# A change to a kernel

A Trainium2 kernel in Tile for eight cores. Each change is traced through the code before it is run; then its result is given, and at the end why.

## The inputs

From the reference program:

~~~python
kernel_name = 'mk_adaln_d1_jaxref_r4_11f3d8'
~~~

The reference program's inputs, by name, type and shape, before any split over the cores:

~~~text
L0_attn_hidden_states: bfloat16 [4, 1024, 512]
L0_attn_q_w: bfloat16 [512, 512]
L0_attn_q_b: bfloat16 [512]
L0_attn_k_w: bfloat16 [32, 512]
L0_attn_k_b: bfloat16 [32]
L0_attn_v_w: bfloat16 [32, 512]
L0_attn_v_b: bfloat16 [32]
L0_attn_o_w: bfloat16 [512, 512]
L0_attn_o_b: bfloat16 [512]
L0_ffn_SU_ug: bfloat16 [512]
L0_ffn_SU_dp: bfloat16 [2048]
L0_ffn_Wscale_ug: bfloat16 [4096]
L0_ffn_Wscale_dp: bfloat16 [512]
L0_ffn_W_up: bfloat16 [2048, 512]
L0_ffn_W_gate: bfloat16 [2048, 512]
L0_ffn_W_down: bfloat16 [512, 2048]
L0_c: bfloat16 [4, 512]
L0_wmod: bfloat16 [512, 3072]
~~~

## The kernel

This version passes the check below.

~~~python
import math
from contextlib import ExitStack
from itertools import chain, islice
import ml_dtypes
import numpy as np
import concourse.bass as bass
from concourse import mybir
from concourse.libnrt import ArmIdentity
from concourse.replica_groups import get_dma_mask_from_physical
BF = mybir.dt.bfloat16
F32 = mybir.dt.float32
AF = mybir.ActivationFunctionType
OP = mybir.AluOpType
AX = mybir.AxisListType
def input_shard_spec():
    ab = ("core_a", "core_b")
    abh = ("core_a", "core_b", "hbm")
    return {
        "L0_attn_hidden_states": (ab, None, None),
        "L0_wmod": (None, abh),
        "L0_ffn_W_up": (abh, None),
        "L0_ffn_W_gate": (abh, None),
        "L0_ffn_W_down": (abh, None),
    }
def _had(n):
    h = np.array([[1.0]])
    while h.shape[0] < n:
        h = np.block([[h, h], [h, -h]])
    return h
def _consts():
    ident = np.eye(128)
    h128 = _had(128)
    a4 = np.zeros((128, 128))
    h4 = _had(4)
    for i in range(32):
        for c in range(4):
            for c2 in range(4):
                a4[i * 4 + c, c2 * 32 + i] = h4[c, c2]
    a16 = np.zeros((128, 128))
    h16 = _had(16)
    for d in range(8):
        for c in range(16):
            for c2 in range(16):
                a16[d * 16 + c, c2 * 8 + d] = h16[c, c2]
    k = np.arange(128)
    tri = (k[:, None] <= k[None, :]).astype(np.float64)
    return np.concatenate([ident, h128, a4, a16, tri], axis=1).astype(ml_dtypes.bfloat16)
def _flags():
    f = np.zeros((2, 128, 4))
    for p in range(2):
        for s in range(4):
            f[p, :, s] = 1.0 if (s % 2 == 1) == (p == 0) else 0.0
    return f.astype(ml_dtypes.bfloat16)
PLACE = {ArmIdentity(k, n=128).logical: ArmIdentity(k, n=128).pa for k in range(128)}
def _route(arm, rank):
    to = PLACE[arm.logical - arm.logical % 8 + rank]
    return to, get_dma_mask_from_physical(arm.pa.phys, to.phys)
def _arrivals(arm):
    first = arm.logical - arm.logical % 8
    return sum(bin(get_dma_mask_from_physical(PLACE[first + r].phys, PLACE[first].phys)).count("1") for r in range(1, 8))
RC_MIN, RC_MAX = 1e-30, 1e20
OWN = ([0, 3, 4, 7], [1, 2, 5, 6])
def kernel(tc, ins, outs):
    nc = tc.nc
    x_in = ins["L0_attn_hidden_states"]
    out = outs[0]
    pid = nc.partition_id()
    par = pid % 2
    cst_d = nc.inline_tensor(_consts(), name="cst_tab")
    flg_d = nc.inline_tensor(_flags(), name="flg_tab")
    with (
        ExitStack() as stack,
        tc.sbuf_pool(name="w", bufs=1) as P,
        tc.sbuf_pool(name="work", bufs=2) as W,
        tc.psum_pool(name="pS", bufs=2) as PS,
        tc.psum_pool(name="pA", bufs=1) as PA,
        tc.psum_pool(name="pM", bufs=3) as PM,
    ):
        slow = []
        def mm(name, dtype=F32, shape=None):
            if slow:
                return PS.tile(shape or [128, 512], dtype, name=name, tag="ps")
            return PM.tile(shape or [128, 512], dtype, name=name, tag="mm")
        cst = P.tile([128, 640], BF, name="cst")
        ident = cst[:, 0:128]
        h128 = cst[:, 128:256]
        a4 = cst[:, 256:384]
        a16 = cst[:, 384:512]
        tri = cst[:, 512:640]
        crow = P.tile([4, 512], BF, name="crow")
        wm = P.tile([128, 4, 384], BF, name="wm")
        xo = P.tile([128, 4, 512], BF, name="xo")
        kvw = P.tile([64, 512], BF, name="kvw")
        qw = P.tile([128, 4, 512], BF, name="qw", tag="t4")
        NR = 65
        rows = P.tile([NR, 128], BF, name="rows")
        vbr = P.tile([1, 32], BF, name="vbr")
        flg = P.tile([128, 4], BF, name="flg")
        raw = P.tile([128, 3, 8, 128], BF, name="raw", tag="t6")
        ow = P.tile([128, 4, 512], BF, name="ow")
        modx = P.tile([128, 8, 8], F32, name="modx")
        wug = [P.tile([128, 8, 2, 4, 128], BF, name=f"wug{h}") for h in range(2)]
        wdn = P.tile([128, 8, 16, 64], BF, name="wdn")
        gat = [P.tile([128, 8, 512], BF, name=f"gat{s}") for s in range(3)]
        gat3 = [P.tile([128, 8, 256], BF, name=f"gat3{c}") for c in range(2)]
        kTt = [P.tile([128, 512], BF, name=f"kT{t}") for t in range(2)]
        vxt = [P.tile([128, 4, 33], BF, name=f"vx{t}") for t in range(2)]
        cc = stack.enter_context(tc.collective(
            replica_groups=[list(range(8))],
            shared_outs=[modx[:], wug[0][:], wug[1][:], wdn[:], kTt[1][:], vxt[1][:]]
            + [g[:] for g in gat + gat3], sems=10))
        stack.enter_context(tc.manual_schedule(engines={
            mybir.EngineType.PE, mybir.EngineType.Activation, mybir.EngineType.DVE,
            mybir.EngineType.Pool, mybir.EngineType.SP}))
        ones = P.tile([128, 128], BF, name="ones")
        nc.vector.memset(ones[:], 1.0)
        warm = P.tile([128, 8], F32, name="warm")
        nc.scalar.activation(warm[:], ones[:, 0:8], AF.Tanh)
        mine_mod = P.tile([128, 8, 8], F32, name="mine_mod")
        nc.vector.memset(mine_mod[:], 0.0)
        vm = P.tile([128, 4, 33], BF, name="vm")
        nc.vector.memset(vxt[0][:, :, 32:33], 1.0)
        mhalf = P.tile([128, 4], F32, name="mhalf")
        nc.vector.memset(mhalf[:], -0.5)
        own_t = [par, 3 - par, par + 4, 7 - par]
        nc.sync.dma_start(out=crow[:], in_=ins["L0_c"][:, :])
        nc.sync.dma_start(out=cst[:], in_=cst_d[:, :])
        for s in range(4):
            nc.sync.dma_start(out=xo[:, s, :], in_=x_in[0, bass.ds(own_t[s] * 128, 128), :])
        nc.sync.dma_start(out=wm[:], in_=ins["L0_wmod"].rearrange("(k p) n -> p k n", p=128))
        nc.sync.dma_start(out=qw[:], in_=ins["L0_attn_q_w"].rearrange("(k p) n -> p k n", p=128))
        nc.sync.dma_start(out=kvw[0:32, :], in_=ins["L0_attn_k_w"][:, :])
        nc.sync.dma_start(out=kvw[32:64, :], in_=ins["L0_attn_v_w"][:, :])
        def raw_src(n):
            return ins[n][:, :].flatten().rearrange("(g q p) -> q g p", q=128, p=128)
        r0 = 0
        for n, k in (("L0_attn_q_b", 4), ("L0_ffn_SU_ug", 4), ("L0_ffn_SU_dp", 16), ("L0_attn_o_b", 4),
                     ("L0_ffn_Wscale_dp", 4), ("L0_ffn_Wscale_ug", 32)):
            q = nc.sync if k == 32 or n == "L0_ffn_SU_dp" else nc.gpsimd
            q.dma_start(out=rows[r0:r0 + k, :], in_=ins[n].rearrange("(c p) -> c p", p=128))
            r0 += k
        kb_row = ins["L0_attn_k_b"].rearrange("(o n) -> o n", o=1)
        nc.gpsimd.dma_start(out=rows[64:65, :].rearrange("o (g n) -> o g n", g=4),
                            in_=kb_row.unsqueeze(1).to_broadcast([1, 4, 32]))
        nc.sync.dma_start(out=vbr[:], in_=ins["L0_attn_v_b"].rearrange("(o n) -> o n", o=1))
        for h in range(2):
            for i, n in enumerate(("L0_ffn_W_up", "L0_ffn_W_gate")):
                nc.sync.dma_start(out=raw[:, i, 4 * h:4 * h + 4, :], in_=raw_src(n)[:, 4 * h:4 * h + 4, :])
        nc.sync.dma_start(out=raw[:, 2, :, :], in_=raw_src("L0_ffn_W_down"))
        nc.sync.dma_start(out=ow[:], in_=ins["L0_attn_o_w"].rearrange("(k p) n -> p k n", p=128))
        nc.sync.dma_start(out=flg[:], in_=flg_d[bass.ds(par, 1), :, :].rearrange("o p f -> p (o f)"))
        class LN:
            def __init__(self, n):
                self.n = n
                self.mv = W.tile([128, 4, 2], F32, name="mv", bufs=3)
                self.rs = W.tile([128, 4], F32, name="rs", bufs=3)
                self.nm = W.tile([128, 4], F32, name="nm", bufs=3)
            def stat(self, i, src):
                st = W.tile([128, 6], F32, name="st", bufs=4)
                nc.vector.bn_stats(st[:], src)
                nc.vector.bn_aggr(self.mv[:, i, :], st[:])
            def root(self, a, b):
                ve = W.tile([128, 4], F32, name="ve", bufs=3)
                nc.vector.tensor_scalar(ve[:, a:b], self.mv[:, a:b, 1], 1e-5, 0.0, OP.add, OP.add)
                nc.gpsimd.tensor_tensor(out=self.rs[:, a:b], in0=ve[:, a:b], in1=mhalf[:, a:b], op=OP.pow)
            def neg(self, a, b):
                nc.vector.scalar_tensor_tensor(self.nm[:, a:b], self.mv[:, a:b, 0], -1.0, self.rs[:, a:b],
                                               OP.mult, OP.mult)
            def act(self, i, dst, src):
                nc.scalar.activation(dst, src, AF.Identity, bias=self.nm[:, i:i + 1], scale=self.rs[:, i:i + 1])
            def pool(self, i, dst, src):
                nc.gpsimd.tensor_scalar(dst, src, self.mv[:, i, 0:1], self.rs[:, i:i + 1], OP.subtract, OP.mult)
            def dve(self, i, dst, src):
                nc.vector.tensor_scalar(dst, src, self.mv[:, i, 0:1], self.rs[:, i:i + 1], OP.subtract, OP.mult)
        def heat(n):
            dum = mm("dum")
            for _ in range(n):
                nc.tensor.matmul(dum[:], ones[:], cst[:, 0:512], start=True, stop=True)
        mine_dn = P.tile([128, 16, 64], BF, name="mine_dn")
        mine_ug = [P.tile([128, 2, 4, 128], BF, name=f"mine_ug{h}") for h in range(2)]
        def prep_ug(h):
            p1s, s1s = [], []
            for i in range(2):
                p1 = mm("p1", shape=[128, 4, 128])
                for g in range(4):
                    nc.tensor.matmul(p1[:, g, :], raw[:, i, 4 * h + g, :], a4, start=True, stop=True)
                p1s.append(p1)
            yield
            for p1 in p1s:
                s1 = W.tile([128, 4, 4, 32], BF, name="s1")
                nc.vector.tensor_copy(out=s1[:].rearrange("p c g i -> p g c i"),
                                      in_=p1[:].rearrange("p g (c i) -> p g c i", c=4))
                s1s.append(s1)
            yield
            for i in range(2):
                p2 = mm("p2", shape=[128, 4, 128])
                nc.tensor.matmul(p2[:], h128, s1s[i][:], start=True, stop=True)
                nc.vector.tensor_tensor(out=mine_ug[h][:, i, :, :], in0=p2[:],
                                        in1=sus[:, 0:4].unsqueeze(2).to_broadcast([128, 4, 128]), op=OP.mult)
                if i == 0:
                    yield
            inc = cc.remote_dma_broadcast_einops(
                wug[h][:].rearrange("p r a c n -> p r (a c n)"), mine_ug[h][:].rearrange("p a c n -> p (a c n)"),
                remote_sem=cc.sems[1 + h], repeat="R p f -> S p R f")
            cc.wait_inc(cc.sems[1 + h], inc, acquire=[wug[h][:]])
            yield
        def prep_dn():
            s1s = []
            for g4 in range(2):
                p1 = mm("p1", shape=[128, 4, 128])
                for g in range(4):
                    nc.tensor.matmul(p1[:, g, :], raw[:, 2, 4 * g4 + g, :], a16, start=True, stop=True)
                s1 = W.tile([128, 4, 128], BF, name="s1")
                nc.vector.tensor_copy(out=s1[:], in_=p1[:])
                s1s.append(s1)
                yield
            for g4 in range(2):
                p3 = mm("p3", shape=[128, 4, 16, 8])
                nc.tensor.matmul(p3[:], h128, s1s[g4][:], start=True, stop=True)
                nc.vector.tensor_tensor(
                    out=mine_dn[:].rearrange("p c (g d) -> p g c d", d=8)[:, 4 * g4:4 * g4 + 4, :, :],
                    in0=p3[:],
                    in1=sus[:, 4:20].unsqueeze(1).unsqueeze(3).to_broadcast([128, 4, 16, 8]), op=OP.mult)
                if g4 == 0:
                    yield
            inc = cc.remote_dma_broadcast_einops(
                wdn[:].rearrange("p r c n -> p r (c n)"), mine_dn[:].rearrange("p c n -> p (c n)"),
                remote_sem=cc.sems[3], repeat="R p f -> S p R f")
            cc.wait_inc(cc.sems[3], inc, acquire=[wdn[:]])
            yield
        qT = P.tile([128, 4, 512], BF, name="qT")
        def xn_t(ss, pts=None):
            pts = pts or [PS.tile([128, 2, 512], BF, name="pth", tag="ps") for _ in range(2)]
            for s in ss:
                for c in range(4):
                    nc.tensor.transpose(pts[c // 2][:, c % 2, 128 * s:128 * s + 128],
                                        xn[:, s, 128 * c:128 * c + 128], ident)
            return pts
        def h_evac(pts, act, c0, c1):
            for ch in range(4):
                dst, src = hT[:, ch, c0:c1], pts[ch // 2][:, ch % 2, c0:c1]
                if (ch < 2) == act:
                    if act:
                        nc.scalar.activation(dst, src, AF.Identity, bias=modc[:, SA + ch:SA + ch + 1],
                                             scale=modc[:, CA + ch:CA + ch + 1])
                    else:
                        nc.vector.tensor_scalar(dst, src, modc[:, CA + ch:CA + ch + 1],
                                                modc[:, SA + ch:SA + ch + 1], OP.mult, OP.add)
        def k_proj():
            pkk = PA.tile([128, 512], F32, name="pkk", tag="pa")
            for c0 in (0, 256):
                cs = slice(c0, c0 + 256)
                for k in range(4):
                    nc.tensor.matmul(pkk[:, cs], kwT[:, k, :, :], hT[:, k, cs], start=(k == 0), stop=(k == 3))
                nc.vector.tensor_scalar(kTt[0][:, cs], pkk[:, cs], cols[:, KB:KB + 1], 0.0, OP.add, OP.add)
                yield
        def to_sibling(sem, pairs):
            for arm in tc.SwitchCoreId([mybir.EngineType.Pool], n=128):
                to, mask = _route(arm, arm.logical % 8 ^ 1)
                for d, a in pairs:
                    cc.remote_dma(d, a, remote_sem=cc.sems[sem], pid=to.pnc, routing_id=to.rid, dma_engine_mask=mask)
                inc = len(pairs) * bin(mask).count("1")
            return inc
        def v_proj():
            pv = mm("pv", shape=[128, 4, 32])
            for s in range(4):
                for k in range(4):
                    nc.tensor.matmul(pv[:, s, :], hT[:, k, 128 * s:128 * s + 128], vwT[:, k, :],
                                     start=(k == 0), stop=(k == 3))
            nc.vector.tensor_tensor(out=vxt[0][:, :, 0:32], in0=pv[:],
                                    in1=vbb[:].unsqueeze(1).to_broadcast([128, 4, 32]), op=OP.add)
        def q_slot(s, share):
            c0 = 128 * s
            pqs = [mm("pq", shape=[128, 2, 128]) for _ in range(2)]
            for f in range(4):
                for k in range(4):
                    nc.tensor.matmul(pqs[f % 2][:, f // 2, :], qwT[:, k, 128 * f:128 * f + 128], hT[:, k, c0:c0 + 128],
                                     start=(k == 0), stop=(k == 3))
            for f in range(4):
                dst, src = qT[:, f, c0:c0 + 128], pqs[f % 2][:, f // 2, :]
                if share and f % 2 == 0:
                    nc.scalar.activation(dst, src, AF.Identity, bias=cols[:, f:f + 1], scale=1.0)
                else:
                    nc.vector.tensor_scalar(dst, src, cols[:, f:f + 1], 0.0, OP.add, OP.add)
        def q_two():
            for f in range(4):
                pq = mm("pq", shape=[128, 256])
                for k in range(4):
                    nc.tensor.matmul(pq[:], qwT[:, k, 128 * f:128 * f + 128], hT[:, k, 256:512],
                                     start=(k == 0), stop=(k == 3))
                nc.vector.tensor_scalar(qT[:, f, 256:512], pq[:], cols[:, f:f + 1], 0.0, OP.add, OP.add)
                yield
        gob = P.tile([128, 512], BF, name="gob")
        gb = P.tile([128, 512], F32, name="gb")
        woT = P.tile([128, 4, 512], BF, name="woT", tag="t4")
        xr = P.tile([128, 4, 512], BF, name="xr")
        def row_bcast(e, dst):
            dgs = []
            for o in range(4):
                dg = W.tile([128, 128], BF, name="dg", bufs=4)
                nc.gpsimd.tensor_scalar(dg[:], ident, brow[:, e, o:o + 1], 0.0, OP.mult, OP.add)
                dgs.append(dg)
            yield
            pb = mm("pb")
            for o in range(4):
                nc.tensor.matmul(pb[:, 128 * o:128 * o + 128], ones[:], dgs[o][:], start=True, stop=True)
            nc.vector.tensor_copy(out=dst[:], in_=pb[:])
            yield
        def xr_steps():
            for s in range(4):
                nc.gpsimd.tensor_tensor(out=xr[:, s, :], in0=xo[:, s, :], in1=gob[:], op=OP.add)
                yield
        def wo_steps():
            for o in range(4):
                nc.gpsimd.tensor_scalar(ow[:, o, :], ow[:, o, :], gates[:, 0, o:o + 1], 0.0, OP.mult, OP.add)
            yield
            for k in range(4):
                pt = mm("pto", BF, [128, 1024])
                for o in range(4):
                    nc.tensor.transpose(pt[:, 128 * o:128 * o + 128], ow[:, o, 128 * k:128 * k + 128], ident)
                nc.vector.tensor_copy(out=woT[:, k, :], in_=pt[:, 0:512])
                yield
        gates = P.tile([128, 2, 4], F32, name="gates")
        sgh = P.tile([128, 16], F32, name="sgh")
        wprod = P.tile([128, 16], F32, name="wprod")
        brow = P.tile([128, 2, 4], F32, name="brow")
        modc = P.tile([128, 24], F32, name="modc")
        SA, CA, GA, SB, CB, GB = (4 * v for v in range(6))
        QB, SUG, SDP, OB, WSD, WSU, WSG, KB = 0, 4, 8, 24, 28, 32, 48, 64
        pcT = mm("pcT", BF, [128, 4, 4])
        for k in range(4):
            nc.tensor.transpose(pcT[:, k, :], crow[:, 128 * k:128 * k + 128], ident[0:4, 0:4])
        cth = P.tile([128, 4, 4], F32, name="cth")
        nc.scalar.activation(cth[:], pcT[:], AF.Tanh, scale=0.5)
        csT = P.tile([128, 4, 4, 2], BF, name="csT")
        nc.vector.scalar_tensor_tensor(csT[:], cth[:].unsqueeze(3).to_broadcast([128, 4, 4, 2]), 1.0,
                                       pcT[:].unsqueeze(3).to_broadcast([128, 4, 4, 2]), OP.add, OP.mult)
        heat(8)
        xn = P.tile([128, 4, 512], BF, name="xn", tag="t8a")
        hT = P.tile([128, 4, 512], BF, name="hT", tag="t8b")
        lo = LN(4)
        lo.stat(0, xo[:, 0, :])
        lo.stat(1, xo[:, 1, :])
        lo.root(0, 2)
        lo.stat(2, xo[:, 2, :])
        pmod = mm("pmod", shape=[128, 3, 8])
        for j in range(3):
            for k in range(4):
                nc.tensor.matmul(pmod[:, j, :], wm[:, k, 128 * j:128 * j + 128], csT[:, k, :, :],
                                 start=(k == 0), stop=(k == 3))
        lo.stat(3, xo[:, 3, :])
        nc.vector.tensor_scalar(mine_mod[:, :, 0:3], pmod[:].rearrange("p j s -> p s j"), 0.5, 0.0, OP.mult, OP.add)
        lo.root(2, 4)
        inc = cc.remote_dma_broadcast_einops(modx[:], mine_mod[:], remote_sem=cc.sems[0],
                                             rearrange="R p S f -> S p R f")
        cc.wait_inc(cc.sems[0], inc, acquire=[modx[:]])
        lo.dve(0, xn[:, 0, :], xo[:, 0, :])
        lo.dve(1, xn[:, 1, :], xo[:, 1, :])
        lo.dve(2, xn[:, 2, :], xo[:, 2, :])
        lo.dve(3, xn[:, 3, :], xo[:, 3, :])
        qwT = P.tile([128, 4, 512], BF, name="qwT")
        kwT = P.tile([128, 4, 4, 32], BF, name="kwT")
        vwT = P.tile([128, 4, 32], BF, name="vwT")
        def qw_t(k, act):
            pt = mm("ptq", BF, [128, 1024])
            for o in range(4):
                nc.tensor.transpose(pt[:, 128 * o:128 * o + 128], qw[:, o, 128 * k:128 * k + 128], ident)
            if act:
                nc.scalar.copy(qwT[:, k, :], pt[:, 0:512])
            else:
                nc.vector.tensor_copy(out=qwT[:, k, :], in_=pt[:, 0:512])
        heat(3)
        prow = mm("prow", BF, [128, 1024])
        nc.tensor.transpose(prow[:, 0:NR], rows[:], ident[0:NR, 0:NR])
        cols = P.tile([128, NR], F32, name="cols")
        pvb = PA.tile([128, 32], F32, name="pvb", tag="pa")
        nc.tensor.matmul(pvb[:], ones[0:1, :], vbr[:], start=True, stop=True)
        vbb = P.tile([128, 32], F32, name="vbb")
        nc.vector.tensor_copy(out=cols[:], in_=prow[:, 0:NR])
        nc.vector.tensor_copy(out=vbb[:], in_=pvb[:])
        qw_t(0, True)
        pts = xn_t(range(0, 2))
        qw_t(1, True)
        pk = mm("pk", BF, [128, 1024])
        for k in range(4):
            nc.tensor.transpose(pk[:, 64 * k:64 * k + 64], kvw[:, 128 * k:128 * k + 128], ident[0:64, 0:64])
        pkv = pk[:, 0:256].rearrange("p (k t f) -> p k t f", k=4, t=2)
        nc.scalar.copy(kwT[:], pkv[:, :, 0, :].unsqueeze(2).to_broadcast([128, 4, 4, 32]))
        nc.scalar.copy(vwT[:], pkv[:, :, 1, :])
        xn_t(range(2, 4), pts)
        nc.vector.tensor_copy(out=modc[:].rearrange("p (r j) -> p r j", j=3), in_=modx[:, :, 0:3])
        for v in (CA, CB):
            nc.vector.tensor_scalar(modc[:, v:v + 4], modc[:, v:v + 4], 1.0, 0.0, OP.add, OP.add)
        sus = P.tile([128, 20], F32, name="sus")
        nc.vector.tensor_scalar(sus[:, 0:4], cols[:, SUG:SUG + 4], 1.0 / math.sqrt(512.0), 0.0, OP.mult, OP.add)
        nc.vector.tensor_scalar(sus[:, 4:20], cols[:, SDP:SDP + 16], 1.0 / math.sqrt(2048.0), 0.0, OP.mult, OP.add)
        for c in (0, 256):
            h_evac(pts, True, c, c + 256)
            h_evac(pts, False, c, c + 256)
        qw_t(2, False)
        qw_t(3, False)
        kp = k_proj()
        next(kp)
        G = nc.gpsimd
        for e, v in enumerate((GA, GB)):
            sg = W.tile([128, 4], F32, name="sg4")
            G.tensor_scalar(sg[:], modc[:, v:v + 4], 0.0, 0.0, OP.is_ge, OP.add)
            mg = W.tile([128, 4], F32, name="mg4")
            G.tensor_scalar(mg[:], modc[:, v:v + 4], 0.25, 0.0, OP.max, OP.add)
            ml = W.tile([128, 4], F32, name="ml4")
            G.tensor_scalar(ml[:], modc[:, v:v + 4], -0.25, 0.0, OP.min, OP.add)
            G.tensor_tensor(out=mg[:], in0=mg[:], in1=ml[:], op=OP.subtract)
            G.tensor_tensor(out=mg[:], in0=mg[:], in1=sg[:], op=OP.mult)
            G.tensor_tensor(out=gates[:, e, :], in0=mg[:], in1=ml[:], op=OP.add)
        G.tensor_tensor(out=brow[:, 0, :], in0=gates[:, 0, :], in1=cols[:, OB:OB + 4], op=OP.mult)
        G.tensor_tensor(out=brow[:, 1, :], in0=gates[:, 1, :], in1=cols[:, WSD:WSD + 4], op=OP.mult)
        ug0, ug1, pdn, wo = prep_ug(0), prep_ug(1), prep_dn(), wo_steps()
        ro, rb, xrs = row_bcast(0, gob), row_bcast(1, gb), xr_steps()
        next(ro)
        q_slot(0, True)
        next(kp)
        cc.wait_inc(cc.sems[8], to_sibling(8, [(kTt[1][:], kTt[0][:])]), acquire=[kTt[1][:]])
        next(wo)
        v_proj()
        cc.wait_inc(cc.sems[9], to_sibling(9, [(vxt[1][:], vxt[0][:])]), acquire=[vxt[1][:]])
        q2 = q_two()
        qTs = P.tile([128, 4, 384], BF, name="qTs")
        def swap(a, b):
            for h in (0, 64):
                nc.sync.dma_start(out=qTs[h:h + 64, :, a - 128:b - 128], in_=qT[64 - h:128 - h, :, a:b])
        def q_one():
            q_slot(1, False)
            swap(128, 256)
            yield
        def vms():
            nc.gpsimd.tensor_tensor(out=vm[:], in0=vxt[1][:],
                                    in1=flg[:].unsqueeze(2).to_broadcast([128, 4, 33]), op=OP.mult)
            nc.vector.tensor_scalar(sgh[:], cols[:, WSG:WSG + 16], 0.5, 0.0, OP.mult, OP.add)
            nc.vector.tensor_tensor(out=wprod[:], in0=sgh[:], in1=cols[:, WSU:WSU + 16], op=OP.mult)
            yield
        scale = 1.0 / math.sqrt(32.0)
        t8a = P.tile([128, 2, 4, 512], BF, name="t8a", tag="t8a")
        attn = t8a[:, 0, :, :]
        xn2 = t8a[:, 1, :, :]
        x1 = P.tile([128, 4, 512], BF, name="x1")
        units = [(0, gp, kind, 0) for kind in "ot" for gp in range(2)]
        for s in range(1, 4):
            for gp in range(2):
                units += [(s, gp, "o", s), (s, gp, "t", s)] + [(s, gp, w, j) for j in range(s) for w in "ot"]
        n = len(units)
        avs = {2: [0], 3: [1], 4: [2, 3]}
        for i in range(4, n, 2):
            avs[i + 2] = [i + 1, i]
        avo = [e for i in sorted(avs) for e in avs[i]]
        avpos = {}
        for s in range(4):
            for gp in range(2):
                es = [e for e in avo if units[e][:2] == (s, gp)]
                for e in es:
                    avpos[e] = (e == es[0], e == es[-1])
        ps_of, pt_of, pa_of = {}, {}, {}
        rcs = P.tile([128, 8, 8, 1], F32, name="rcs")
        def qk4(a):
            for i in (a, a + 1):
                ps_of[i] = PS.tile([128, 2, 4, 128], F32, name="ps", tag="ps")
            for i in (a, a + 1):
                s, gp, kind, j = units[i]
                t, kc = int(kind == "t"), 128 * j
                for u in range(2):
                    if s == 0 or i == a:
                        r, q = 64 * gp + 32 * u, qT[:, :, 128 * s:128 * s + 128]
                    else:
                        r, q = 64 * (1 - gp) + 32 * u, qTs[:, :, 128 * (s - 1):128 * s]
                    nc.tensor.matmul(ps_of[i][:, u, :, :], kTt[t][r:r + 32, kc:kc + 128], q[r:r + 32],
                                     start=True, stop=True)
        def ex(i):
            s, gp, kind, j = units[i]
            pT = W.tile([128, 8, 128], BF, name="pT", bufs=5)
            nc.scalar.activation(pT[:], ps_of.pop(i)[:].rearrange("p u f q -> p (u f) q"), AF.Exp, scale=scale)
            if kind == "o" and j == s:
                nc.gpsimd.affine_select(out=pT[:], in_=pT[:], pattern=[[0, 8], [1, 128]], compare_op=OP.is_ge,
                                        fill=0.0, base=0, channel_multiplier=-1)
            pt_of[i] = pT
        def av(i):
            s, gp, kind, j = units[i]
            first, last = avpos[i]
            if first:
                if (s, gp) == (0, 1):
                    pa_of[s, gp] = mm("pa2", shape=[128, 8, 33])
                else:
                    pa_of[s, gp] = PA.tile([128, 8, 33], F32, name="pa", tag="pa")
            pa, pT = pa_of[s, gp], pt_of.pop(i)
            v = vxt[0][:, j, :] if kind == "o" else (vm[:, j, :] if j == s else vxt[1][:, j, :])
            for e in range(8):
                nc.tensor.matmul(pa[:, e, :], pT[:, e, :], v, start=(first and e == 0), stop=(last and e == 7),
                                 skip_group_check=True)
            if last:
                rc = rcs[:, 2 * s + gp, :, :]
                nc.vector.reciprocal(rc, pa[:, :, 32:33])
                for u in range(2):
                    nc.vector.tensor_tensor(
                        out=attn[:, s, :].rearrange("p (f g d) -> p g f d", g=4, d=32)[:, 2 * gp + u],
                        in0=pa[:, 4 * u:4 * u + 4, 0:32],
                        in1=rc[:, 4 * u:4 * u + 4, :].to_broadcast([128, 4, 32]), op=OP.mult)
        good = P.tile([1, 1], mybir.dt.int32, name="good")
        def range_check():
            ge = P.tile([128, 64], F32, name="ge")
            rcf = rcs[:].rearrange("p a b o -> p (a b o)")
            nc.vector.tensor_scalar(ge[:], rcf, RC_MIN, 0.0, OP.is_ge, OP.add)
            nc.vector.scalar_tensor_tensor(ge[:], rcf, RC_MAX, ge[:], OP.is_le, OP.mult)
            cnt = P.tile([128, 1], F32, name="cnt")
            nc.vector.tensor_reduce(out=cnt[:], in_=ge[:], axis=AX.X, op=OP.add)
            cntb = P.tile([128, 1], BF, name="cntb")
            nc.vector.tensor_copy(out=cntb[:], in_=cnt[:])
            yield
            pc = mm("pc")
            nc.tensor.matmul(pc[0:1, 0:1], cntb[:], ones[:, 0:1], start=True, stop=True)
            nc.vector.tensor_copy(out=good[:], in_=pc[0:1, 0:1])
            yield
        def slow_attention():
            cau = P.tile([128, 128], F32, name="cau")
            nc.gpsimd.tensor_scalar(cau[:], ones[:], 0.0, 0.0, OP.mult, OP.add)
            nc.gpsimd.affine_select(out=cau[:], in_=cau[:], pattern=[[-1, 128]], compare_op=OP.is_ge, fill=-1e30,
                                    base=0, channel_multiplier=1)
            flb = P.tile([128, 4], F32, name="flb")
            nc.vector.tensor_scalar(flb[:], flg[:], -1.0, 1e30, OP.add, OP.mult)
            for s in range(4):
                n = 128 * (s + 1)
                for h in range(16):
                    f, r = h // 4, 32 * (h % 4)
                    sc = P.tile([128, 2, 512], F32, name="sc", tag="t6")
                    for t in range(2):
                        px = mm("px")
                        nc.tensor.matmul(px[:, 0:n], qT[r:r + 32, f, 128 * s:128 * s + 128],
                                         kTt[t][r:r + 32, 0:n], start=True, stop=True)
                        if s:
                            nc.vector.tensor_copy(out=sc[:, t, 0:n - 128], in_=px[:, 0:n - 128])
                        if t == 0:
                            nc.vector.tensor_tensor(out=sc[:, 0, n - 128:n], in0=px[:, n - 128:n], in1=cau[:], op=OP.add)
                        else:
                            nc.vector.tensor_scalar(sc[:, 1, n - 128:n], px[:, n - 128:n], flb[:, s:s + 1], 0.0,
                                                    OP.add, OP.add)
                    mx = W.tile([128, 1], F32, name="mx")
                    nc.vector.tensor_reduce(out=mx[:], in_=sc[:, :, 0:n], axis=AX.XY, op=OP.max)
                    nc.vector.tensor_scalar(mx[:], mx[:], -scale, 0.0, OP.mult, OP.add)
                    pq = W.tile([128, 2, 512], BF, name="pq2", bufs=1)
                    nc.scalar.activation(pq[:, :, 0:n], sc[:, :, 0:n], AF.Exp, bias=mx[:], scale=scale)
                    pt = mm("ptx", BF, [128, 8, 128])
                    for j in range(s + 1):
                        for t in range(2):
                            nc.tensor.transpose(pt[:, 4 * t + j, :], pq[:, t, 128 * j:128 * j + 128], ident)
                    pT = W.tile([128, 8, 128], BF, name="pT", bufs=5)
                    for t in range(2):
                        nc.vector.tensor_copy(out=pT[:, 4 * t:4 * t + s + 1, :], in_=pt[:, 4 * t:4 * t + s + 1, :])
                    pa = mm("pax")
                    for j in range(s + 1):
                        for t in range(2):
                            nc.tensor.matmul(pa[:, 0:33], pT[:, 4 * t + j, :], vxt[t][:, j, :],
                                             start=(j == 0 and t == 0), stop=(j == s and t == 1))
                    rx = W.tile([128, 1], F32, name="rx")
                    nc.vector.reciprocal(rx[:], pa[:, 32:33])
                    nc.vector.tensor_scalar(attn[:, s, 32 * h:32 * h + 32], pa[:, 0:32], rx[:], 0.0, OP.mult, OP.add)
        h2Ta = P.tile([128, 2, 4, 256], BF, name="h2Ta")
        def o_steps(s):
            pt = mm("pta", BF, [128, 1024])
            for k in range(4):
                nc.tensor.transpose(pt[:, 128 * k:128 * k + 128], attn[:, s, 128 * k:128 * k + 128], ident)
            aT = W.tile([128, 4, 128], BF, name="aT")
            nc.vector.tensor_copy(out=aT[:].rearrange("p k q -> p (k q)"), in_=pt[:, 0:512])
            yield
            po = mm("po")
            for k in range(4):
                nc.tensor.matmul(po[:], aT[:, k, :], woT[:, k, :], start=(k == 0), stop=(k == 3))
            nc.vector.tensor_tensor(out=x1[:, s, :], in0=po[:], in1=xr[:, s, :], op=OP.add)
            l = LN(1)
            l.stat(0, x1[:, s, :])
            l.root(0, 1)
            yield
            l.dve(0, xn2[:, s, :], x1[:, s, :])
            yield
            pt = mm("pt2", BF, [128, 4, 128])
            for k in range(4):
                nc.tensor.transpose(pt[:, k, :], xn2[:, s, 128 * k:128 * k + 128], ident)
            yield
            for k in range(4):
                nc.vector.tensor_scalar(h2Ta[:, s // 2, k, 128 * (s % 2):128 * (s % 2) + 128], pt[:, k, :],
                                        modc[:, CB + k:CB + k + 1], modc[:, SB + k:SB + k + 1], OP.mult, OP.add)
            yield
        gTa_of, late = [], []
        def gta(half, m, c0, c1):
            if not gTa_of:
                gTa_of.append(P.tile([128, 2, 16, 256], BF, name="gTa"))
            return gTa_of[0][:, half, m, c0:c1]
        def up_steps(half, c0=0, c1=256, ms=range(16)):
            n = c1 - c0
            for mi in ms:
                r, hf = mi % 8, mi // 8
                m = 2 * r + hf
                if late and mi % 5 < 2:
                    pf = PS.tile([128, 2, n], F32, name="pfs", tag="ps")
                else:
                    pf = mm("pf", shape=[128, 2, n])
                for a in (1, 0):
                    for k in range(4):
                        nc.tensor.matmul(pf[:, a, :], wug[hf][:, r, a, k, :], h2Ta[:, half, k, c0:c1],
                                         start=(k == 0), stop=(k == 3))
                th = W.tile([128, n], F32, name="th", bufs=3)
                nc.scalar.activation(th[:], pf[:, 1, :], AF.Tanh, scale=sgh[:, m:m + 1])
                z = W.tile([128, n], BF, name="z", bufs=3)
                nc.vector.scalar_tensor_tensor(z[:], th[:], 1.0, pf[:, 1, :], OP.add, OP.mult)
                nc.vector.scalar_tensor_tensor(gta(half, m, c0, c1), pf[:, 0, :], wprod[:, m:m + 1], z[:],
                                               OP.mult, OP.mult)
                yield
        pd_of = {}
        def down(s):
            if not slow:
                pd_of[s] = mm("pd")
            for c in range(16):
                nc.tensor.matmul(pd_of[s][:], gta(s // 2, c, 128 * (s % 2), 128 * (s % 2) + 128), wdn[:, :, c, :],
                                 start=(c == 0), stop=(c == 15))
        def final(s):
            fin = gat[s][:, 0, :]
            nc.vector.tensor_tensor(out=fin, in0=pd_of[s][:], in1=gb[:], op=OP.mult)
            nc.vector.tensor_tensor(out=fin, in0=fin, in1=x1[:, s, :], op=OP.add)
        def store(dst, s, a, b):
            for p in range(2):
                t = OWN[p][s]
                nc.sync.dma_start(
                    out=out[:, 128 * t:128 * t + 128, a:b].rearrange("b p d -> p b d"),
                    in_=dst[:].rearrange("q (b t) d -> q t b d", t=2)[:, p, :, :])
        def gather(sem, parts):
            for arm in tc.SwitchCoreId([mybir.EngineType.Pool, mybir.EngineType.SP], n=128):
                rank = arm.logical % 8
                if rank:
                    to, mask = _route(arm, 0)
                    for dst, *_ in parts:
                        cc.remote_dma(dst[:, rank, :], dst[:, 0, :], remote_sem=cc.sems[sem], pid=to.pnc,
                                      routing_id=to.rid, dma_engine_mask=mask)
                else:
                    cc.wait_inc(cc.sems[sem], len(parts) * _arrivals(arm), acquire=[p[0][:, 1:8, :] for p in parts])
                    for part in parts:
                        store(*part)
        osteps = [o_steps(s) for s in range(4)]
        ups = chain(*[up_steps(0, c, c + 128, range(m, m + 8)) for m in (0, 8) for c in (0, 128)],
                    up_steps(1, 0, 128))
        o = osteps
        vmg = vms()
        q1 = q_one()
        q1 = q_one()
        plan = {
            0: [q1, ro], 1: [ug0], 2: [vmg, ug0, wo], 3: [wo, xrs], 4: [wo, ug0], 5: [wo, ug0],
            6: [o[0], q2], 7: [q2, o[0]], 8: [q2, q2, o[0]], 9: [o[0], o[0]], 10: [ug1, xrs], 11: [ug1],
            12: [ug1], 13: [o[1]], 14: [ug1], 15: [o[1], xrs], 16: [o[1]], 17: [o[1], o[1]], 19: [pdn], 21: [pdn, xrs],
            22: [pdn], 23: [pdn],
            25: [o[2]], 27: [o[2], rb], 28: [o[2]], 29: [o[2], o[2]], 30: [rb],
        }
        RATE = {i: 2.4 for i in range(10, n, 2)}
        RATE[10] = 1.5
        done = 0
        def fill(rate):
            nonlocal done
            fill.acc += rate
            while fill.acc >= 1:
                done += next(ups, 1) is None
                fill.acc -= 1
        fill.acc = 0.0
        qk4(0)
        for i in range(0, n, 2):
            ex(i)
            ex(i + 1)
            for e in avs.get(i, []):
                av(e)
            for g in plan.get(i, []):
                next(g, None)
            fill(RATE.get(i, 0))
            if i + 2 < n:
                qk4(i + 2)
            for e in avs.get(i + 1, []):
                av(e)
            for g in plan.get(i + 1, []):
                next(g, None)
            if i == 8:
                swap(256, 512)
        for e in avs[n]:
            av(e)
        fill(2)
        next(osteps[3])
        while done < 32:
            fill(1)
        late.append(True)
        fast = done - 32
        next(osteps[3])
        rchk = range_check()
        next(rchk)
        E = mybir.EngineType
        branchers = (E.PE, E.Activation, E.DVE, E.Pool)
        next(osteps[3])
        down(0)
        next(rchk)
        next(osteps[3])
        next(osteps[3])
        down(1)
        ok = nc.values_load(good[0:1, 0:1], engines=branchers, min_val=0, max_val=8192,
                            skip_runtime_bounds_check_because="a count of at most 8192 rows; only compared, not an offset")
        with tc.If(ok < 8192, preferred_fallthrough_block=True):
            slow.append(True)
            slow_attention()
            for s in range(4):
                for _ in o_steps(s):
                    pass
            for _ in chain(up_steps(0), islice(up_steps(1, 0, 128), fast)):
                pass
            down(0)
            down(1)
            slow.clear()
        final(0)
        final(1)
        gather(4, [(gat[0], 0, 0, 512), (gat[1], 1, 0, 512)])
        for _ in ups:
            pass
        down(2)
        final(2)
        gather(5, [(gat[2], 2, 0, 512)])
        for _ in up_steps(1, 128, 256):
            pass
        for h in range(2):
            pd = PS.tile([128, 256], F32, name="pdh", tag="ps")
            for c in range(16):
                nc.tensor.matmul(pd[:], gta(1, c, 128, 256), wdn[:, 4 * h:4 * h + 4, c, :],
                                 start=(c == 0), stop=(c == 15))
            fin = gat3[h][:, 0, :]
            nc.vector.tensor_tensor(out=fin, in0=pd[:], in1=gb[:, 256 * h:256 * h + 256], op=OP.mult)
            nc.vector.tensor_tensor(out=fin, in0=fin, in1=x1[:, 3, 256 * h:256 * h + 256], op=OP.add)
            gather(6 + h, [(gat3[h], 3, 256 * h, 256 * h + 256)])
~~~

## The check

Each version is built for the chip and then run in the instruction-level simulator with its race detector on. The run must end, and the outputs must be finite and agree with the reference within bounds. A version can fail by a data race, a semaphore race, a deadlock, NaN or inf, wrong values, a read of memory that it has not written, or a refusal by the build. The simulator fills memory that was never written with NaN and refuses most reads of bytes that still belong to an earlier tile. Tile gives a tile its slot at its first write; tiles of one tag take their slots in the order in which the code first writes them, while other ready work may be reordered; a deadlock over slots is found when the kernel is built. The race detector takes semaphore waits and drains, with what follows from them, as order. Queue order serves between TensorE's matmuls and transposes, except in the row-tile case below; on another engine it does not order a compute instruction's write after an earlier compute instruction's read, whatever the distance. It also counts as data races, when nothing orders them, two engines on one PSUM bank and 32-partition quadrant, reads included; two matmuls from different row tiles of one tiling mode into one bank and quadrant; and two Pool instructions in which different Q7 cores both read or both write the same 16 partitions, the cores being counted from each operand's start partition. A wait on an engine's compute instruction covers its earlier compute instructions. Most reads of SBUF or PSUM bytes last written under another tensor's name are refused, padding included.

## Change 1, to the kernel above

~~~diff
--- before.py
+++ after.py
@@ -74,12 +74,17 @@
         tc.sbuf_pool(name="work", bufs=2) as W,
         tc.psum_pool(name="pS", bufs=2) as PS,
         tc.psum_pool(name="pA", bufs=1) as PA,
-        tc.psum_pool(name="pM", bufs=3) as PM,
+        tc.psum_pool(name="pM", bufs=2) as PM,
+        tc.psum_pool(name="pX", bufs=1) as PX,
     ):
-        slow = []
+        slow, third = [], [True, 0]
         def mm(name, dtype=F32, shape=None):
             if slow:
                 return PS.tile(shape or [128, 512], dtype, name=name, tag="ps")
+            if third[0]:
+                third[1] += 1
+                if third[1] % 3 == 0:
+                    return PX.tile(shape or [128, 512], dtype, name=name, tag="mx")
             return PM.tile(shape or [128, 512], dtype, name=name, tag="mm")
         cst = P.tile([128, 640], BF, name="cst")
         ident = cst[:, 0:128]
@@ -424,13 +429,13 @@
         v_proj()
         cc.wait_inc(cc.sems[9], to_sibling(9, [(vxt[1][:], vxt[0][:])]), acquire=[vxt[1][:]])
         q2 = q_two()
-        qTs = P.tile([128, 4, 384], BF, name="qTs")
-        def swap(a, b):
+        qTs = P.tile([128, 4, 256], BF, name="qTs")
+        def swap():
             for h in (0, 64):
-                nc.sync.dma_start(out=qTs[h:h + 64, :, a - 128:b - 128], in_=qT[64 - h:128 - h, :, a:b])
+                nc.sync.dma_start(out=qTs[h:h + 64, :, :], in_=qT[64 - h:128 - h, :, 256:512])
+            yield
         def q_one():
             q_slot(1, False)
-            swap(128, 256)
             yield
         def vms():
             nc.gpsimd.tensor_tensor(out=vm[:], in0=vxt[1][:],
@@ -444,13 +449,14 @@
         xn2 = t8a[:, 1, :, :]
         x1 = P.tile([128, 4, 512], BF, name="x1")
         units = [(0, gp, kind, 0) for kind in "ot" for gp in range(2)]
-        for s in range(1, 4):
+        units += [(1, gp, kind, j) for j in range(2) for kind in "ot" for gp in range(2)]
+        for s in range(2, 4):
             for gp in range(2):
                 units += [(s, gp, "o", s), (s, gp, "t", s)] + [(s, gp, w, j) for j in range(s) for w in "ot"]
         n = len(units)
-        avs = {2: [0], 3: [1], 4: [2, 3]}
-        for i in range(4, n, 2):
-            avs[i + 2] = [i + 1, i]
+        avs = {2: [0], 3: [1]}
+        for i in range(2, n, 2):
+            avs[i + 2] = [i, i + 1] if i < 12 else [i + 1, i]
         avo = [e for i in sorted(avs) for e in avs[i]]
         avpos = {}
         for s in range(4):
@@ -467,10 +473,10 @@
                 s, gp, kind, j = units[i]
                 t, kc = int(kind == "t"), 128 * j
                 for u in range(2):
-                    if s == 0 or i == a:
+                    if s < 2 or i == a:
                         r, q = 64 * gp + 32 * u, qT[:, :, 128 * s:128 * s + 128]
                     else:
-                        r, q = 64 * (1 - gp) + 32 * u, qTs[:, :, 128 * (s - 1):128 * s]
+                        r, q = 64 * (1 - gp) + 32 * u, qTs[:, :, 128 * (s - 2):128 * (s - 1)]
                     nc.tensor.matmul(ps_of[i][:, u, :, :], kTt[t][r:r + 32, kc:kc + 128], q[r:r + 32],
                                      start=True, stop=True)
         def ex(i):
@@ -485,8 +491,9 @@
             s, gp, kind, j = units[i]
             first, last = avpos[i]
             if first:
-                if (s, gp) == (0, 1):
-                    pa_of[s, gp] = mm("pa2", shape=[128, 8, 33])
+                if s < 2 and gp:
+                    third[0] = False
+                    pa_of[s, gp] = PX.tile([128, 8, 33], F32, name="pa2", tag="mx")
                 else:
                     pa_of[s, gp] = PA.tile([128, 8, 33], F32, name="pa", tag="pa")
             pa, pT = pa_of[s, gp], pt_of.pop(i)
@@ -495,6 +502,7 @@
                 nc.tensor.matmul(pa[:, e, :], pT[:, e, :], v, start=(first and e == 0), stop=(last and e == 7),
                                  skip_group_check=True)
             if last:
+                third[0] |= (s, gp) == (1, 1)
                 rc = rcs[:, 2 * s + gp, :, :]
                 nc.vector.reciprocal(rc, pa[:, :, 32:33])
                 for u in range(2):
@@ -614,7 +622,7 @@
         pd_of = {}
         def down(s):
             if not slow:
-                pd_of[s] = mm("pd")
+                pd_of[s] = mm("pd") if s else PA.tile([128, 512], F32, name="pd0", tag="pa")
             for c in range(16):
                 nc.tensor.matmul(pd_of[s][:], gta(s // 2, c, 128 * (s % 2), 128 * (s % 2) + 128), wdn[:, :, c, :],
                                  start=(c == 0), stop=(c == 15))
@@ -641,21 +649,17 @@
                     for part in parts:
                         store(*part)
         osteps = [o_steps(s) for s in range(4)]
-        ups = chain(*[up_steps(0, c, c + 128, range(m, m + 8)) for m in (0, 8) for c in (0, 128)],
-                    up_steps(1, 0, 128))
+        ups = chain(up_steps(0, 0, 128), up_steps(0, 128, 256), up_steps(1, 0, 128))
         o = osteps
         vmg = vms()
-        q1 = q_one()
-        q1 = q_one()
+        q1, sw = q_one(), swap()
         plan = {
-            0: [q1, ro], 1: [ug0], 2: [vmg, ug0, wo], 3: [wo, xrs], 4: [wo, ug0], 5: [wo, ug0],
-            6: [o[0], q2], 7: [q2, o[0]], 8: [q2, q2, o[0]], 9: [o[0], o[0]], 10: [ug1, xrs], 11: [ug1],
-            12: [ug1], 13: [o[1]], 14: [ug1], 15: [o[1], xrs], 16: [o[1]], 17: [o[1], o[1]], 19: [pdn], 21: [pdn, xrs],
-            22: [pdn], 23: [pdn],
-            25: [o[2]], 27: [o[2], rb], 28: [o[2]], 29: [o[2], o[2]], 30: [rb],
+            0: [q1, ro], 1: [ug0], 2: [vmg, ug0, wo], 3: [wo, ug0, xrs], 4: [wo], 5: [ug0, wo], 6: [o[0], q2],
+            7: [q2, o[0]], 8: [q2], 9: [q2, sw, ug1, xrs], 10: [o[0], ug1], 11: [o[0], o[0], ug1], 13: [ug1],
+            14: [o[1], xrs], 15: [o[1]], 18: [o[1]], 19: [o[1]], 20: [o[1], xrs], 21: [pdn], 23: [pdn], 25: [o[2]],
+            26: [pdn], 27: [o[2]], 29: [pdn], 30: [o[2]], 31: [o[2], o[2]], 33: [rb], 35: [rb],
         }
-        RATE = {i: 2.4 for i in range(10, n, 2)}
-        RATE[10] = 1.5
+        RATE = {i: 2.4 for i in range(12, n, 2)}
         done = 0
         def fill(rate):
             nonlocal done
@@ -679,27 +683,27 @@
                 av(e)
             for g in plan.get(i + 1, []):
                 next(g, None)
-            if i == 8:
-                swap(256, 512)
         for e in avs[n]:
             av(e)
-        fill(2)
-        next(osteps[3])
         while done < 32:
             fill(1)
         late.append(True)
-        fast = done - 32
-        next(osteps[3])
         rchk = range_check()
-        next(rchk)
         E = mybir.EngineType
         branchers = (E.PE, E.Activation, E.DVE, E.Pool)
-        next(osteps[3])
+        o3 = osteps[3]
+        next(rchk)
+        fill(1)
+        next(o3)
         down(0)
         next(rchk)
-        next(osteps[3])
-        next(osteps[3])
+        next(o3)
+        fill(2)
+        next(o3)
         down(1)
+        next(o3)
+        next(o3)
+        fast = done - 32
         ok = nc.values_load(good[0:1, 0:1], engines=branchers, min_val=0, max_val=8192,
                             skip_runtime_bounds_check_because="a count of at most 8192 rows; only compared, not an offset")
         with tc.If(ok < 8192, preferred_fallthrough_block=True):
~~~

### Trace

1. The hunks, in order.
 - Pools: `pM` drops from 3 to 2 buffers and `pX` (1 buffer, tag "mx") is added. While `third[0]` is set, `mm` sends every third call to it.
 - `qTs` shrinks to [128,4,256]. `swap` becomes a one-step generator over columns 256:512, and `q_one` no longer swaps.
 - `units`: s=1 is reordered as j, kind, gp. `avs` changes to match.
 - `qk4`: the direct `qT` branch covers s<2, and the `qTs` index uses s-2.
 - `av`: gp=1 of s=0 and s=1 takes `PX` and clears `third[0]`. The last of (1,1) sets it again.
 - `down(0)` takes tag "pa".
 - `ups`, `plan`, `RATE`, and the tail with `fast` are reordered.

2. PSUM space. A `ps` tile [128,2,4,128] fp32 is 4096 bytes, so 2 banks; two buffers take 4. PA 1 + PM 2 + PX 1 gives 8 of 8. An "mx" tile is at most 512 fp32 or 1024 bf16, 2 KiB. The 256-wide `up_steps(0)` runs only under `slow`, in PS. The banks fit exactly.

3. Units by hand. 0..3 are s=0. 4..7 are s=1 j=0 (o0, o1, t0, t1), and 8..11 are j=1. 12..17 and 18..23 are s=2; 24..31 and 32..39 are s=3, so n=40. `avs`: 2:[0], 3:[1], 4:[2,3], 6:[4,5], 8:[6,7], 10:[8,9], 12:[10,11], 14:[13,12], up to 40:[39,38]. Every unit is consumed once, and `avs[n]` exists. At most four `pT` are live against five buffers.

4. `qk4` rows. Pair (4,5) has gp 0 and 1: rows 0,32 and 64,96 of `qT` and of the four-times-repeated K. Each `[u]` is 512 fp32, its own bank, so the four row tiles write four banks. Pair (12,13) has gp 0 twice: unit 13 reads `qTs` rows 64,96, columns 0:128, which hold `qT` rows 0..63, columns 256:384. For s=3 the columns are 128:256, from 384:512. The indexing agrees with the new `swap`.

5. Is `qTs` written in time? `q2` runs at plan 6, 7, 8, 9, so its fourth f is done at 9, and `sw` follows it in that list. `qk4(12)` is issued at i=10. The write precedes the first read in program order, and Tile adds the wait for the DMA. s=1 columns of `qT` come from `q1` at plan 0, ahead of `qk4(4)` at i=2.

6. Accumulation in PA and PX. (0,0) and (1,0) use PA; (0,1) and (1,1) use PX. Interleaved groups therefore sit in different banks. Does `start` only on e=0 suffice? The Trainium skill's PSUM page says a first matmul clears the bits over the whole bank and quadrants, so e=1..7 overwrite clear columns and later units add. (1,0) starts at i=6, after (0,0) ended at i=4. (2,0) starts at 14, after av(10) at 12.

7. Can the single PX slot deadlock? Counting `mm` calls: pcT 1, dum 2, pmod 3 (PX), dum 4, prow 5, ptq 6 (PX), ptq 7, pk 8, ptq 9 (PX), ptq 10, pq 11, pq 12 (PX), pv 13, `q_one` 14 and 15 (PX), pb 16, p1 17 and p1 18 (PX). Call 18 is held from plan 1 until `ug0`'s copies at plan 2. av(1) writes PX at 3, after those DVE copies are issued; nothing ahead of them on DVE needs a later matmul. Call 19 is pto, in PM. From av(1) until av(11), `mm` uses PM alone, so no foreign tile falls between the two `pa2`. The second `pa2` (i=6) waits only for the (0,1) normalisation issued at i=4.

8. With two PM slots, is a pair of held tiles ever met by a third request? `ug1` at plan 9 takes both slots with its p1s. Next come `xrs`, av(8), av(9) and o[0]'s third step, `l.dve`; none calls `mm`. Then `ug1` at plan 10 issues both copies. `pt2` of o[1] is held from 19 to 20: only av and ex lie between. o[0] and o[2] run their fourth and fifth steps together at 11 and 31. This closes.

9. Generator counts. ug0: 1,2,3,5. wo: one early, then 2,3,4,5. ug1: 9,10,11,13. pdn: 21,23,26,29. o[0]: 6,7,10,11,11. o[1]: 14,15,18,19,20. o[2]: 25,27,30,31,31. xrs: 3,9,14,20, each ahead of its `po`. rb: 33,35. All complete. attn s=1 is finished at i=12, before plan 14; s=2 at i=24, before plan 25.

10. Fill. From i=12 at 2.4 a trip, done runs 2, 4, 7, 9, about 12 at i=20, 16 at i=24, 19 at i=26, 31 at i=36, 33 at i=38. Does item 17 read an unwritten `h2Ta`? It needs s=1, written at plan 20; it is issued at i=26. Item 33 needs s=2, written at plan 31; it is issued at i=38. `wug[1]` is first used at the ninth item, i=18, after its wait at plan 13.

11. Tail. All eight `rcs` groups exist before `rchk`. fill(1) and fill(2) bring done to 36, so `fast`=4, taken after the last fill, and the slow path redoes exactly those items. `pd0` takes PA after (3,1), and nothing in the If takes PA: slow `mm` is PS. `pd` of s=1 holds one slot over the If; only `pt2` follows before `final(1)`. `o3` gets five steps, ending before the If, so `h2Ta` for s=3 is ready for the last `up_steps`.

12. Unread `dum` tiles: could a reused bank meet another row tile? A following K=128 matmul is the same row tile, and `pk` with K=64 would be another tiling mode than the 128-row `dum`. The race rule names row tiles of one tiling mode, so this does not trip it.

13. Weighing. No fault was found. The riskiest new access is `pa2` in the lone "mx" slot, closed by the `s1` copies at plan 2 and by `third[0] = False`. Next is `ug1` filling both PM slots, closed by plan 10 ahead of any other `mm`. The forecast is a pass, with slot ordering in the builder as the residual doubt.

Verdict before the run: it passes the check (chance of passing: 87 in 100).

### Result

The version passed the check.

## Why change 1 passed

A near version deadlocked:

~~~text
concourse.bass_interp.DeadlockException: Deadlock detected!
Tile pf_2031 (needed by I-2032, InstMatmult from kernel.py::613) is waiting for a slot of tag 'mx' of pool 'pX' (bufs=1); all of that tag's slots are held by pd_1996.
If the tiles on a line above must be live at the same time, raise bufs= for their tag or give some of them another tag.
Core 0, ins I-2033, InstMatmult from kernel.py::613 deadlocked waiting for instruction I-2032, InstMatmult from kernel.py::613 to start in instruction I-2033
Core 0, ins I-2034, InstMatmult from kernel.py::613 deadlocked waiting for instruction I-2033, InstMatmult from kernel.py::613 to start in instruction I-2034
[cut]
~~~

From that version to this one:

~~~diff
--- before.py
+++ after.py
@@ -623,5 +623,5 @@
         def down(s):
             if not slow:
-                pd_of[s] = mm("pd")
+                pd_of[s] = mm("pd") if s else PA.tile([128, 512], F32, name="pd0", tag="pa")
             for c in range(16):
                 nc.tensor.matmul(pd_of[s][:], gta(s // 2, c, 128 * (s % 2), 128 * (s % 2) + 128), wdn[:, :, c, :],
~~~

The place where the near version broke is the result of `down(0)`. It is written before the `If` and read only by `final(0)` after it, with more `mm` calls between. The line that keeps it right is `pd_of[s] = mm("pd") if s else PA.tile([128, 512], F32, name="pd0", tag="pa")`.

The rotation comes from the code: every third counted `mm` call takes the single `PX` buffer. Counted by hand, 64 calls precede the tail. The item of `fill(1)` has mi=1 and, with `late` set, goes to `PS`; `pta` of `o3` is 65. In the near version `pd` was then 66, so "mx". `pc` was 67, `po` 68, and the mi=2 item of `fill(2)` 69, "mx" again. Its slot could come free only through `final(0)`, which is written later. The message names that pair: `pf_2031` waits for 'mx' held by `pd_1996`.

In this version `pd0` sits in `PA`, where (3,1) is finished and nothing asks for "pa" again. `pc` becomes 66 and is copied out at once, `po` 67, the two `pf` 68 and 69, `pd` of s=1 70, `pt2` 71. The last two occupy the two `PM` slots, and no further `mm` call is written before `final(1)`; under `slow`, `mm` uses `PS`.

On a chip. No chip run of this version is shown, and a pass in the simulator leaves that open.

The trace in hindsight. The forecast was right. Step 11 decided it: `pd0` in `PA`, free after (3,1), and only `pt2` between `pd` of s=1 and `final(1)`. It did not carry step 7's count into the tail, so it missed that the old `mm("pd")` for s=0 would be call 66, an "mx" call. Step 13 ranked `pa2` as the riskiest access; the near run shows that the tail could deadlock.

Step 12 rests partly on an inference about tiling modes. The pass settles the builder's slot ordering, which step 13 left as residual doubt.

To carry over. When a change rotates PSUM tiles by a call counter into a one-buffer tag, count the calls through to the tail, and check that no later call lands on that tag before the reader of the tile that holds it is written.
